# Overlapping-window attention, layer norm, top-two routed experts, second layer norm

A Trainium2 kernel in raw Bass, and a series of changes to it. Each change is traced through the code, then its result is given.

The first block runs 16 steps of 512 tokens, each with seven window units, and `all_steps` emits the same step sequence on every engine: two Python steps, a `Fori` loop, then four Python steps. The sync queue loads inputs and shuffles halves through DRAM, PE computes scores and outputs into PSUM, ACT does the exponentials and copies, and DVE and gpsimd do maxima, norms and routing. Counting semaphores order everything, with two-deep buffers selected by `par`. Two steps behind, each token's row is scattered into its experts' regions of `slots`, carrying a gate and a token number. A second block runs the experts over 512-row chunks and scatters to `results` by token number, and a third sums, normalises and stores.

## The inputs

The reference program's inputs, by name, type and shape:

~~~text
L0_attn_hidden_states: float32 [32, 256, 128]
L0_attn_Wq: float32 [128, 128]
L0_attn_bq: float32 [128]
L0_attn_Wk: float32 [128, 128]
L0_attn_bk: float32 [128]
L0_attn_Wv: float32 [128, 128]
L0_attn_bv: float32 [128]
L0_attn_Wo: float32 [128, 128]
L0_attn_bo: float32 [128]
L0_attn_pos_bias: float32 [16, 64, 64]
L0_ffn_router_w: float32 [8, 128]
L0_ffn_w_gate: float32 [8, 128, 256]
L0_ffn_w_up: float32 [8, 128, 256]
L0_ffn_w_down: float32 [8, 256, 128]
~~~

## The kernel

This version passes the check below. Parts that the changes do not touch are left out, as marked.

~~~python
from contextlib import ExitStack
import concourse.bass as bass
from concourse import mybir
F32 = mybir.dt.float32
F32R = mybir.dt.float32r
F16 = mybir.dt.float16
BF16 = mybir.dt.bfloat16
U32 = mybir.dt.uint32
I32 = mybir.dt.int32
ALU = mybir.AluOpType
ACT = mybir.ActivationFunctionType
AX_X = mybir.AxisListType.X
P = 128
B, S, DM = 32, 256, 128
H, W, STRIDE = 16, 64, 32
D = DM // H
E, HID = 8, 256
EPS = 1e-5
EULER = 2.718281828459045
SCALE = 1.0 / float(D) ** 0.5
STEPS = B // 2
TOK = 2 * S
TT = TOK // P
CHUNKS = B * S // TOK
N_TOK = B * S
TOP = 2
ROW = DM + 2
REGION = N_TOK + TOK
FULL = TOP * N_TOK // TOK
SPARE = E - 1
SLOT_CHUNKS = FULL + SPARE
AHEAD = 4
G = 4
C = 4
UNITS = [(0, 64), (128, 192), (256, 320), (384, 448), (32, 96), (288, 352), (160, 416)]
NU = len(UNITS)
SHARES = [(1.0, 0.5), (0.5, 0.5), (0.5, 1.0 / 3.0), (2.0 / 3.0, 1.0)]
HALF_UNITS = (4, 3)
def share(first_token):
    w = (first_token % S) // STRIDE
    return 0 if w == 0 else 3 if w == 6 else 2 if w == 5 else 1
def place(j, g):
    return 4 * g + j
def build(nc, x, wq, bq, wk, bk, wv, bv, wo, bo, bias, bias_t, rw_t, wg, wu, wd, out):
    x1_dram = nc.dram_tensor("x1_dram", (B * S, DM), F32, kind="Internal").ap()
    scratch = nc.dram_tensor("scratch", (2, 2, 4, C, D * G, TOK), F16, kind="Internal").ap()
    slots = nc.dram_tensor("slots", (E * REGION + SPARE * TOK, ROW), F32, kind="Internal").ap()
    results = nc.dram_tensor("results", (TOP * N_TOK + (E + SPARE) * TOK, DM), F32, kind="Internal").ap()
# ... lines 49 to 52 left out
    with ExitStack() as ctx:
        def sb(name, shape, dt=F32):
            return ctx.enter_context(nc.sbuf_tensor(name, shape, dt))
        def sem(name):
            return ctx.enter_context(nc.semaphore(name))
        bank = [ctx.enter_context(nc.psum_tensor(f"bank{i}", [P, 512], F32)) for i in range(2)]
        score_ps = ctx.enter_context(nc.psum_tensor("score_ps", [P, 2, 512], F32))
        scoret_ps = ctx.enter_context(nc.psum_tensor("scoret_ps", [P, 2, 512], F32))
        o_ps = ctx.enter_context(nc.psum_tensor("o_ps", [P, 512], F32))
        ctx_ps = ctx.enter_context(nc.psum_tensor("ctx_ps", [P, 512], F32))
# ... lines 63 to 82 left out
        def sb(name, shape, dt=F32):
            return attention.enter_context(nc.sbuf_tensor(name, shape, dt))
# ... lines 85 to 146 left out
        st_ready, exp_done, pv_done = sem("st_ready"), sem("exp_done"), sem("pv_done")
        recip_done, norm_done = sem("recip_done"), sem("norm_done")
        ctx_done, ctxt_ready, wo_ps = sem("ctx_done"), sem("ctxt_ready"), sem("wo_ps")
        res_done, stats_done, mv_done = sem("res_done"), sem("stats_done"), sem("mv_done")
# ... lines 151 to 157 left out
        gate_ps, up_ps, silu_done, h_done = sem("gate_ps"), sem("up_ps"), sem("silu_done"), sem("h_done")
        y_ps, scaled, result_out = sem("y_ps"), sem("scaled"), [sem("result_out0"), sem("result_out1")]
        final_in = [sem(f"final_in{n}") for n in range(AHEAD)]
        sum_done, acc_done = sem("sum_done"), sem("acc_done")
        stats2_done, mv2_done, ve2_done, rstd2_done, y_done, y_out = (
            sem(n) for n in ("stats2_done", "mv2_done", "ve2_done", "rstd2_done", "y_done", "y_out"))
        N_CONST = 8
        LINKS = 15
        def after(eng, semaphore, count):
            if not isinstance(count, int) or count > 0:
                eng.wait_ge(semaphore, count)
        def settle(eng):
            eng.nop(nofuse=True)
        def there(k):
            return not isinstance(k, int) or k < STEPS
        def routed(k):
            return not isinstance(k, int) or k > 1
        def all_steps(eng, step):
            step(0, 0, True, False)
            step(1, 1, False, False)
            with eng.Fori(1, STEPS // 2 - 2) as t:
                step(2 * t, 0, False, False)
                step(2 * t + 1, 1, False, False)
            for i in range(STEPS - 4, STEPS):
                step(i, i % 2, False, i == STEPS - 1)
        def maxt_at(n):
            return o_ps[0:HALF_UNITS[n] * H, 144 + n * P:144 + (n + 1) * P]
        def ranks_at(k):
            if isinstance(k, int) and k >= STEPS - 2:
                return score_ps[:, k % 2, 0:(TT + 1) * E]
            return bank[0][:, 0:(TT + 1) * E]
        def scatter(k):
            nc.gpsimd.wait_ge(chain, LINKS * (k + 1))
            settle(nc.gpsimd)
            nc.gpsimd.wait_ge(rows_made, k + 1)
            settle(nc.gpsimd)
            for c in range(TOP):
                for q in range(TT):
                    n = TT * c + q
                    nc.gpsimd.indirect_dma_start(slots, bass.IndirectOffsetOnAxis(ap=slot_at[:, n:n + 1], axis=0),
                                                 rows_sb[:, c, q, :], None).then_inc(scattered, 16)
        with nc.Block() as block:
            @block.sync
            def _(sp):
                for dst, src in ((w_q, wq), (w_k, wk), (w_v, wv), (w_o, wo)):
                    sp.dma_start(dst[:, :], src).then_inc(consts_in, 16)
                for dst, src in ((b_q, bq), (b_k, bk), (b_v, bv)):
                    sp.dma_start(dst[:, :], src.rearrange("(p a) -> p a", a=1)).then_inc(consts_in, 16)
                sp.dma_start(b_o[:, :], bo.rearrange("(a d) -> a d", a=1).to_broadcast([P, DM])).then_inc(consts_in, 16)
                def load(k, par):
                    after(sp, xt_ps, k)
                    settle(sp)
                    sp.dma_start(x_sb[:, par, :, :], x_steps[k]).then_inc(x_in, 16)
                def load_residual(k, par):
                    after(sp, res_done, k - 1)
                    settle(sp)
                    after(sp, xb_ready, k)
                    settle(sp)
                    sp.dma_start(xb_sb[:, par, :, :], x_steps[k]).then_inc(xb_in, 16)
# ... lines 217 to 221 left out
                def halves_out(k, par):
                    after(sp, s_stacked, 80 * (k - 1))
                    settle(sp)
                    after(sp, t_stacked, 80 * (k - 1))
                    settle(sp)
                    for n in range(2):
                        sp.wait_ge(halves, 4 * k + 2 * n + 2)
                        settle(sp)
                        for c in range(C):
                            part = c % 2 if n == 0 else c // 2
                            sp.dma_start(scratch[par, n, :, c, :, :], qk_hl[:, n, part, :]).then_inc(scratched, 16)
                    sp.wait_ge(scratched, 16 * 2 * C * (k + 1))
                    settle(sp)
# ... lines 235 to 245 left out
                def stacks_s(k, par):
                    after(sp, s_ready, NU * (k - 1))
                    settle(sp)
                    stacks(k, par, 0, s_stacked)
                def stacks_t(k, par):
                    after(sp, st_ready, NU * (k - 1))
                    settle(sp)
                    stacks(k, par, 1, t_stacked)
                def weights():
                    sp.dma_start(wgu_sb[:, :, 0:HID], wg.rearrange("e d h -> d e h")).then_inc(w_in, 16)
                    sp.dma_start(wgu_sb[:, :, HID:2 * HID], wu.rearrange("e d h -> d e h")).then_inc(w_in, 16)
                    sp.dma_start(wd_sb[:, :, :, :], wd.rearrange("e (n p) d -> p e n d", p=P)).then_inc(w_in, 16)
                def rows(k, n):
                    after(sp, st_ready, NU * k if n else NU * k - 3)
                    settle(sp)
                    sp.wait_ge(maxt_ready[n], k + 1)
                    settle(sp)
                    units = slice(4 * n * H, (4 * n + HALF_UNITS[n]) * H)
                    for a in range(2):
                        sp.dma_start(max_rows[a:a + 1, units, :],
                                     maxt_sb[n][:, 64 * a:64 * a + 64]).then_inc(rows_in[n], 16)
                def store(k, par):
                    sp.wait_ge(x1_done, k + 1)
                    settle(sp)
                    sp.dma_start(x1_steps[k], x1_sb[:, par, :, :]).then_inc(x1_out, 16)
                def step(i, par, first, last):
                    if there(i + 1):
                        stacks_t(i + 1, 1 - par)
                    if not first:
                        rows(i, 1)
                    if there(i + 3):
                        load(i + 3, 1 - par)
                    if there(i + 2):
                        halves_out(i + 2, par)
                        stacks_s(i + 2, par)
                    if there(i + 1):
                        load_residual(i + 1, 1 - par)
                        rows(i + 1, 0)
                    if not first:
                        store(i - 1, 1 - par)
                load(1, 1)
                load_residual(0, 0)
                halves_out(0, 0)
                stacks_s(0, 0)
                stacks_t(0, 0)
                load(2, 0)
                halves_out(1, 1)
                stacks_s(1, 1)
                sp.wait_ge(rows_cleared, 1)
                rows(0, 0)
                rows(0, 1)
                weights()
                sp.wait_ge(fill_made, 2)
                for n in range(SPARE):
                    at = E * REGION + n * TOK
                    sp.dma_start(slots[at:at + TOK, :].rearrange("(t p) c -> p t c", p=P), fill[:, n, :, :]).then_inc(filled, 16)
                all_steps(sp, step)
                store(STEPS - 1, 1)
                sp.wait_ge(x1_out, 16 * STEPS)
            @block.gpsimd
            def _(pool):
                count = [0]
                def link(ins):
                    count[0] += 1
                    ins.then_inc(made, 1)
                    pool.wait_ge(made, count[0])
                link(pool.memset(ident[:, :], 0.0))
                link(pool.affine_select(out=ident[:, :], in_=ident[:, :], compare_op=ALU.not_equal, fill=1.0, base=0,
                                        pattern=[[-1, P]], channel_multiplier=1))
                link(pool.memset(fold_f[:, :], 0.0))
                for base in (0, 64, -64):
                    link(pool.affine_select(out=fold_f[:, :], in_=fold_f[:, :], compare_op=ALU.not_equal, fill=1.0,
                                            base=base, pattern=[[-1, P]], channel_multiplier=1))
                link(pool.tensor_copy(fold[:, :], fold_f[:, :]))
                link(pool.memset(half[:, :], 1.0))
                link(pool.affine_select(out=half[:, :], in_=half[:, :], compare_op=ALU.is_ge, fill=0.0, base=0,
                                        pattern=[[1, P]], channel_multiplier=-64))
                link(pool.affine_select(out=half[:, :], in_=half[:, :], compare_op=ALU.is_ge, fill=0.0, base=63,
                                        pattern=[[-1, P]], channel_multiplier=64))
                pool.memset(minus_half[:, :], -0.5).then_inc(first_constants, 1)
                def add_bias(k, par):
                    pool.wait_ge(xb_in, 16 * (k + 1))
                    settle(pool)
                    pool.tensor_tensor(xb_sb[:, par, :, :], xb_sb[:, par, :, :],
                                       b_o[:, :].unsqueeze(1).to_broadcast([P, TT, P]), ALU.add).then_inc(xb_ready, 1)
                def split(k):
                    after(pool, scratched, 16 * 2 * C * k)
# ... lines 333 to 338 left out
                def norm(k, par):
                    pool.wait_ge(mv_done, k + 1)
                    settle(pool)
                    pool.tensor_scalar(ve[:, :], mean_var[:, :, 1], EPS, None, ALU.add).then_inc(ve_done, 1)
                    pool.wait_ge(ve_done, k + 1)
                    pool.tensor_tensor(rstd[:, :], ve[:, :], minus_half[:, :], ALU.pow).then_inc(rstd_done, 1)
# ... lines 345 to 351 left out
                def powers(k):
                    pool.wait_ge(neg_done, k + 1)
                    settle(pool)
                    pool.tensor_tensor(expo[:, :], euler[:, :], neg_top[:, :], ALU.pow).then_inc(expo_done, 1)
                def step(i, par, first, last):
                    if routed(i):
                        powers(i - 2)
                    if there(i + 2):
                        split(i + 2)
                    if not first:
                        norm(i - 1, 1 - par)
                    if there(i + 1):
                        add_bias(i + 1, 1 - par)
                    if routed(i):
                        scatter(i - 2)
                pool.wait_ge(first_constants, 1)
                pool.wait_ge(consts_in, 16 * N_CONST)
                split(0)
                link(pool.memset(diag[:, :, :, :], 0.0))
                for n, shares in enumerate(SHARES):
                    for q in range(4):
                        link(pool.tensor_scalar(diag[32 * q:32 * q + 32, q // 2, n, :], fold_f[32 * q:32 * q + 32, 0:64],
                                                shares[q % 2], None, ALU.mult))
                link(pool.iota(lane[:, :], pattern=[[1, E]], base=0, channel_multiplier=0,
                               allow_small_or_imprecise_dtypes=True))
                link(pool.iota(counts[:, 1, :], pattern=[[REGION, E]], base=0, channel_multiplier=0,
                               allow_small_or_imprecise_dtypes=True))
                link(pool.memset(ones[:, :], 1.0))
                link(pool.affine_select(out=tri[:, :], in_=ones[:, :], compare_op=ALU.is_gt, fill=0.0, base=0,
                                        pattern=[[1, P]], channel_multiplier=-1))
                link(pool.memset(member[:, :, :], 0.0))
                for c in range(TOP):
                    for q in range(TT):
                        link(pool.iota(rows_sb[:, c, q, DM + 1:DM + 2], pattern=[[0, 1]], base=TOP * P * q + c - TOP * TOK,
                                       channel_multiplier=TOP, allow_small_or_imprecise_dtypes=True))
                link(pool.memset(v_sb[:, :, :, :, :, :], 0.0))
                for a in range(2):
                    for par in range(2):
                        link(pool.memset(v_sb[64 * a:64 * a + 64, par, :, :, a, D:D + 1], 1.0))
                pool.memset(euler[:, :], EULER).then_inc(constants, 1)
                pool.wait_ge(constants, 1)
                add_bias(0, 0)
                split(1)
                pool.memset(fill[:, :, :, :], 0.0).then_inc(fill_made, 1)
                pool.wait_ge(fill_made, 1)
                pool.iota(fill[:, :, :, DM + 1], pattern=[[TOK, E], [P, TT]], base=TOP * N_TOK + E * TOK, channel_multiplier=1,
                          allow_small_or_imprecise_dtypes=True).then_inc(fill_made, 1)
                all_steps(pool, step)
                powers(STEPS - 2)
                norm(STEPS - 1, 1)
                scatter(STEPS - 2)
                powers(STEPS - 1)
                pool.wait_ge(filled, 16 * SPARE)
                pool.tensor_scalar(fill[:, :, :, DM + 1], fill[:, :, :, DM + 1], -float(E * TOK), None, ALU.add).then_inc(fill_made, 1)
            @block.scalar
            def _(act):
# ... lines 408 to 410 left out
                def xt_copy(k, par):
                    act.wait_ge(xt_ps, k + 1)
                    after(act, v_ps, 2 * (k - 1))
                    act.copy(xt_sb[:, par, :], bank[1][:, :]).then_inc(xt_ready, 1)
                def qk_copy(k):
                    for n, (b, s) in enumerate(((b_qs, SCALE), (b_k, 1.0))):
                        act.wait_ge(qk_ps, 2 * k + n + 1)
                        after(act, halves, 4 * k - 2 + 2 * n)
                        act.activation(qk_f[:, n, :], bank[n][:, :], ACT.Identity, bias=b[:, :], scale=s).then_inc(qk_copied, 1)
# ... lines 420 to 428 left out
                def x1_copy(k):
                    act.wait_ge(x1t_ps, k + 1)
                    act.copy(x1t_sb[:, :], bank[1][:, :]).then_inc(x1t_ready, 1)
# ... lines 432 to 439 left out
                def ctx_copy(k):
                    act.wait_ge(ctx_done, NU * (k + 1))
                    after(act, wo_ps, k)
                    act.activation(ctxt_sb[:, :], ctx_ps[:, :], ACT.Identity, bias=b_v[:, :], scale=1.0).then_inc(ctxt_ready, 1)
                def step(i, par, first, last):
                    for u in range(NU):
                        act.wait_ge(st_ready, NU * i + u + 1)
                        after(act, pv_done, NU * i + u - 1)
                        act.activation(prob[:, (par + u) % 2, :], scoret_ps[:, :, :].rearrange("p b c -> p (b c)"),
                                       ACT.Exp).then_inc(exp_done, 1)
                        if u == 0 and there(i + 2):
                            xt_copy(i + 2, par)
                        if u == 1 and not first:
                            ctx_copy(i - 1)
                        if u == 1 and there(i + 2):
                            qk_copy(i + 2)
                        if u == 3 and there(i + 1):
                            v_copy(i + 1, 1 - par, 0)
                        if u == 4 and there(i + 1):
                            v_copy(i + 1, 1 - par, 1)
                        if u == 4 and routed(i):
                            rows_copy(i - 2, par)
                        if u == 5 and not first:
                            x1_copy(i - 1)
# ... lines 464 to 475 left out
            def _(dve):
# ... lines 477 to 484 left out
                def maximum(k, par, v, ps=score_ps):
                    dve.wait_ge(s_ready, NU * k + v + 1)
                    dve.tensor_reduce(neg_max[:, par, v, :], ps[:, :, :].rearrange("p b (h k) -> p (b h) k", k=W),
                                      AX_X, ALU.max, negate=True).then_inc(max_done, 1)
                def max_copy(k, n):
                    dve.wait_ge(maxt_ps[n], k + 1)
                    after(dve, rows_in[n], 32 * k)
                    dve.tensor_copy(maxt_sb[n][:, :], maxt_at(n)).then_inc(maxt_ready[n], 1)
                def normalise(i, par, u):
# ... lines 494 to 499 left out
                    dve.tensor_tensor(o_sb[:, (par + u) % 2, :, :, :].rearrange("p a h d -> p h a d"), o[:, :, :, 0:D],
                                      recip[:, :, :].unsqueeze(3).to_broadcast([P, 8, 2, D]), ALU.mult).then_inc(norm_done, 1)
                def residual(k, par):
                    dve.wait_ge(wo_ps, k + 1)
                    dve.wait_ge(xb_ready, k + 1)
                    after(dve, x1_done, k)
                    dve.tensor_tensor(res[:, :, :], bank[0][:, :].rearrange("p (t d) -> p t d", t=TT), xb_sb[:, par, :, :],
                                      ALU.add).then_inc(res_done, 1)
                    dve.wait_ge(res_done, k + 1)
                    for t in range(TT):
# ... lines 510 to 516 left out
                def link(ins, k, n):
                    ins.then_inc(chain, 1)
                    dve.wait_ge(chain, LINKS * k + n)
                    settle(dve)
                def logit_copy(k):
                    dve.wait_ge(logit_ps, k + 1)
                    settle(dve)
                    link(dve.tensor_copy(logit[:, :, :], bank[1][:, 0:TT * E].rearrange("p (t e) -> p t e", t=TT)), k, 1)
                def top_two(k):
                    for t in range(TT):
                        last = dve.max(top[:, t, :], logit[:, t, :])
                    link(last, k, 2)
                    dve.tensor_scalar(neg_top[:, :].rearrange("p (t c) -> p t c", t=TT), top[:, :, 0:TOP], -1.0, None,
                                      ALU.mult).then_inc(neg_done, 1)
                    for t in range(TT):
                        last = dve.max_index(top_at[:, t, :], top[:, t, :], logit[:, t, :])
                    link(last, k, 3)
                    link(dve.tensor_copy(top_f[:, :, :], top_at[:, :, 0:TOP]), k, 4)
                    for c in range(TOP):
                        last = dve.tensor_tensor(pick[:, c, :, :], lane[:, :].unsqueeze(1).to_broadcast([P, TT, E]),
                                                 top_f[:, :, c:c + 1].to_broadcast([P, TT, E]), ALU.is_equal)
                    link(last, k, 5)
                    link(dve.tensor_tensor(member[:, 0:TT, :], pick[:, 0, :, :], pick[:, 1, :, :], ALU.add), k, 6)
                def gates(k):
                    dve.wait_ge(expo_done, k + 1)
                    settle(dve)
                    link(dve.tensor_scalar(expo1[:, :], expo[:, :], 1.0, None, ALU.add), k, 7)
                    link(dve.reciprocal(gate2[:, :, :].rearrange("p t c -> p (t c)"), expo1[:, :]), k, 8)
                    link(dve.scalar_tensor_tensor(out=gsum[:, :], in0=gate2[:, :, 0], scalar=1e-10, in1=gate2[:, :, 1],
                                                  op0=ALU.add, op1=ALU.add), k, 9)
                    link(dve.reciprocal(ginv[:, :], gsum[:, :]), k, 10)
                    after(dve, scattered, 16 * TOP * TT * k)
                    settle(dve)
                    last = dve.tensor_tensor(rows_sb[:, :, :, DM], gate2[:, :, :].rearrange("p t c -> p c t"),
                                             ginv[:, :].unsqueeze(1).to_broadcast([P, TOP, TT]), ALU.mult)
                    last = dve.tensor_scalar(rows_sb[:, :, :, DM + 1], rows_sb[:, :, :, DM + 1], float(TOP * TOK), None,
                                             ALU.add)
                    link(last, k, 11)
                def places(k, par):
                    dve.wait_ge(rank_ps, k + 1)
                    settle(dve)
                    ranks = ranks_at(k).rearrange("p (t e) -> p t e", t=TT + 1)
                    dve.tensor_tensor(slot_of[:, :, :], ranks[:, 0:TT, :],
                                      counts[:, 1 - par, :].unsqueeze(1).to_broadcast([P, TT, E]), ALU.add)
                    link(dve.tensor_tensor(counts[:, par, :], ranks[:, TT, :], counts[:, 1 - par, :], ALU.add), k, 12)
                    for c in range(TOP):
                        last = dve.tensor_tensor(picked[:, c, :, :], pick[:, c, :, :], slot_of[:, :, :], ALU.mult)
                    link(last, k, 13)
                    link(dve.tensor_reduce(slot_f[:, :], picked[:, :, :, :].rearrange("p c t e -> p (c t) e"), AX_X, ALU.add),
                         k, 14)
                    link(dve.tensor_copy(slot_at[:, :], slot_f[:, :]), k, 15)
                def step(i, par, first, last):
                    for u in range(NU):
                        if u == 0 and routed(i):
                            logit_copy(i - 2)
                        if u == 6 and routed(i):
                            places(i - 2, par)
                        if there(i + 1):
                            maximum(i + 1, 1 - par, u)
                        if u == 0 and not first:
                            normalise(i - 1, 1 - par, NU - 1)
                            max_copy(i, 1)
                        if u >= 1:
                            normalise(i, par, u - 1)
                        if u == 0 and routed(i):
                            top_two(i - 2)
                        if u == 2 and not first:
                            residual(i - 1, 1 - par)
                        if u == 4 and there(i + 1):
                            max_copy(i + 1, 0)
                        if u == 4 and routed(i):
                            gates(i - 2)
# ... lines 589 to 606 left out
            def _(pe):
# ... lines 608 to 610 left out
                def turn_x(k, par):
                    pe.wait_ge(x_in, 16 * (k + 1))
                    if isinstance(k, int) and k < 2:
                        after(pe, qk_copied, 2 * k)
                    elif isinstance(k, int) and k < 4:
                        pe.wait_ge(v_copied, 2 * k - 3)
                    else:
                        pe.wait_ge(chain, LINKS * (k - 4) + 1)
                    for t in range(TT):
                        last = pe.transpose(bank[1][:, t * P:(t + 1) * P], x_sb[:, par, t, :], ident[:, :])
                    last.then_inc(xt_ps, 1)
                def project_qk(k, par):
# ... lines 623 to 627 left out
                    for n, w in enumerate((w_q, w_k)):
                        pe.matmul(bank[n][:, :], w[:, :], xt_sb[:, par, :], start=True, stop=True).then_inc(qk_ps, 1)
                def turn_x1(k, par):
                    pe.wait_ge(x1_done, k + 1)
# ... lines 632 to 688 left out
                def bias_s(k, v, ps=score_ps, behind=0):
                    after(pe, max_done, NU * k + v - behind)
                    for n in range(2):
                        for a in range(2):
                            rows = slice(64 * a, 64 * a + 64)
                            pe.matmul(ps[rows, n, :], fold[:, rows], bias_hl[:, 0, n * 512:n * 512 + 512],
                                      start=True, stop=False, skip_group_check=True)
# ... lines 696 to 702 left out
                def scores(k, par, v, ps=score_ps):
                    if v == 0:
                        pe.wait_ge(s_stacked, 80 * (k + 1))
                    products(ps, par, v, 0, 1).then_inc(s_ready, 1)
# ... lines 707 to 719 left out
                def values(i, par, u):
                    n = NU * i + u
                    pe.wait_ge(exp_done, n + 1)
                    if u == 0:
                        pe.wait_ge(v_copied, 2 * (i + 1))
                    after(pe, norm_done, n)
                    if u == 0:
                        pe.wait_ge(maxt_ready[1], i + 1)
                    if u == 4:
                        pe.wait_ge(maxt_ready[0], min(i + 2, STEPS) if isinstance(i, int) else i + 2)
                    for h in range(H):
                        rows = slice(64 * (h % 2), 64 * (h % 2) + 64)
                        cols = slice(18 * (h // 2), 18 * (h // 2) + 18)
                        last = pe.matmul(o_ps[rows, cols], prob[:, (par + u) % 2, h * W:(h + 1) * W],
                                         v_sb[:, par, u, h, :, :].rearrange("p a d -> p (a d)"), start=True, stop=True)
                    last.then_inc(pv_done, 1)
                def context(i, par, u):
                    pe.wait_ge(norm_done, NU * i + u + 1)
                    if u == 0:
                        after(pe, ctxt_ready, i)
                    settle(pe)
                    for a in range(2):
                        t0 = UNITS[u][a]
                        for e in range(2):
                            rows = slice(64 * e, 64 * e + 64)
                            last = pe.matmul(ctx_ps[rows, t0:t0 + W],
                                             o_sb[:, (par + u) % 2, a, :, :].rearrange("p h d -> p (h d)"),
                                             diag[:, e, share(t0), :], start=(u == 0 and a == 0), stop=(u == NU - 1),
                                             skip_group_check=True)
                    last.then_inc(ctx_done, 1)
                def project_out(k):
                    pe.wait_ge(ctxt_ready, k + 1)
                    if there(k + 3):
                        pe.wait_ge(qk_copied, 2 * (k + 3) + 1)
                    else:
                        pe.wait_ge(chain, LINKS * (k - 2) + 12)
                    for t in range(TT):
                        last = pe.matmul(bank[0][:, t * P:(t + 1) * P], ctxt_sb[:, t * P:(t + 1) * P], w_o[:, :],
                                         start=True, stop=True)
                    last.then_inc(wo_ps, 1)
                def turn_maxima(k, par, n, before):
                    pe.wait_ge(max_done, NU * k + (NU if n else 4))
                    after(pe, maxt_ready[n], k)
                    settle(pe)
                    after(pe, norm_done, before)
                    settle(pe)
                    units = slice(4 * n, 4 * n + HALF_UNITS[n])
                    pe.transpose(maxt_at(n), neg_max[:, par, units, :].rearrange("p u h -> p (u h)"),
                                 ident[:, :]).then_inc(maxt_ps[n], 1)
                def step(i, par, first, last):
                    for u in range(NU):
                        bias_t(i, u)
                        scores_t(i, par, u)
                        if there(i + 1):
                            bias_s(i + 1, u)
                            scores(i + 1, 1 - par, u)
                        if u < 2 and not first:
                            context(i - 1, 1 - par, NU - 2 + u)
                        if u == 0 and not first:
                            turn_maxima(i, par, 1, NU * i - 1)
                            values(i - 1, 1 - par, NU - 1)
                        if u >= 2:
                            context(i, par, u - 2)
                        if u == 4 and there(i + 1):
                            turn_maxima(i + 1, 1 - par, 0, NU * i + 3)
                        if u >= 1:
                            values(i, par, u - 1)
                        if u == 0 and there(i + 2):
                            turn_x(i + 2, par)
                        if u == 1 and there(i + 2):
                            project_qk(i + 2, par)
                        if u == 2 and not first:
                            project_out(i - 1)
                        if u == 3 and there(i + 1):
                            project_v(i + 1, 1 - par, 0)
                        if u == 4 and there(i + 1):
                            project_v(i + 1, 1 - par, 1)
                        if u == 5 and not first:
                            turn_x1(i - 1, 1 - par)
                        if u == 5 and routed(i):
                            ranks(i - 2)
                        if u == 6 and not first:
                            logits(i - 1)
                for k in range(2):
                    turn_x(k, k)
                    project_qk(k, k)
                project_v(0, 0, 0)
                project_v(0, 0, 1)
                pe.wait_ge(dve_made, 2)
                for v in range(NU):
                    bias_s(0, v, (score_ps, scoret_ps)[v % 2], 1)
                    scores(0, 0, v, (score_ps, scoret_ps)[v % 2])
                turn_maxima(0, 0, 0, 0)
                pe.wait_ge(maxt_ready[0], 1)
                turn_maxima(0, 0, 1, 0)
                pe.wait_ge(constants, 1)
                all_steps(pe, step)
                context(STEPS - 1, 1, NU - 2)
                values(STEPS - 1, 1, NU - 1)
                ranks(STEPS - 2)
                context(STEPS - 1, 1, NU - 1)
                project_out(STEPS - 1)
                turn_x1(STEPS - 1, 1)
                logits(STEPS - 1)
                ranks(STEPS - 1)
        attention.close()
        def sb(name, shape, dt=F32):
            return ctx.enter_context(nc.sbuf_tensor(name, shape, dt))
        wgu_hi = sb("wgu_hi", [P, 2, 2 * HID], F32R)
        wgu_lo = sb("wgu_lo", [P, 2, 2 * HID], F32R)
        taken = sb("taken", [P, E])
        region = sb("region", [P, E])
        marks = sb("marks", [P, E, CHUNKS])
# ... lines 833 to 848 left out
        h_sb = sb("h_sb", [P, 2, 2, TOK])
        scaled_sb = sb("scaled_sb", [P, 2, TT, DM])
        result_at = [sb(f"result_at{n}", [P, TT], U32) for n in range(2)]
        with nc.Block() as block:
            def table_value(eng, table, s, largest):
                at = table[0:1, s:s + 1] if isinstance(s, int) else table[0:1, bass.ds(s, 1)]
                return eng.value_load(at, min_val=0, max_val=largest)
            def all_chunks(eng, chunk):
                chunk(0, 0, 0)
                chunk(1, 1, 0)
# ... lines 859 to 865 left out
            def _(sp):
# ... lines 867 to 871 left out
                sp.wait_ge(filled, 16 * (SPARE + E))
                sp.wait_ge(scattered, 16 * TOP * TT * STEPS)
                sp.wait_ge(tables, 1)
                def load(s, par):
                    after(sp, xt2_ps, s - 1)
                    settle(sp)
                    after(sp, meta_taken, s - 1)
                    settle(sp)
                    at = table_value(sp, first_at, s, E * REGION + (SPARE - 1) * TOK)
                    sp.dma_start(xin[:, par, :, :],
                                 slots[bass.ds(at, TOK), :].rearrange("(t p) c -> p t c", p=P)).then_inc(load_in[par], 16)
                def chunk(s, par, pair):
                    load(s, par)
                all_chunks(sp, chunk)
            @block.gpsimd
            def _(pool):
                pool.iota(region[:, :], pattern=[[REGION, E]], base=0, channel_multiplier=0,
                          allow_small_or_imprecise_dtypes=True).then_inc(table_at, 1)
                pool.iota(marks[:, :, :], pattern=[[0, E], [TOK, CHUNKS]], base=0, channel_multiplier=0,
                          allow_small_or_imprecise_dtypes=True).then_inc(table_at, 1)
                pool.iota(upto[:, :, :], pattern=[[1, E], [-1, E]], base=0, channel_multiplier=0,
                          allow_small_or_imprecise_dtypes=True).then_inc(table_at, 1)
                pool.iota(number[:, :, :], pattern=[[1, SLOT_CHUNKS], [0, E]], base=0, channel_multiplier=0,
                          allow_small_or_imprecise_dtypes=True).then_inc(table_at, 1)
                scatter(STEPS - 1)
                def chunk(s, par, pair):
                    pool.wait_ge(scaled, s + 1)
                    settle(pool)
                    for t in range(TT):
                        pool.indirect_dma_start(results, bass.IndirectOffsetOnAxis(ap=result_at[par][:, t:t + 1], axis=0),
                                                scaled_sb[:, par, t, :], None).then_inc(result_out[par], 16)
                all_chunks(pool, chunk)
                for par in range(2):
# ... lines 905 to 907 left out
                def high(s, par):
                    act.wait_ge(xt2_ps, s + 1)
                    after(act, up_ps, 2 * (s - 1))
                    settle(act)
                    act.copy(x_hi[:, par, :], bank[par][:, :]).then_inc(x_high, 1)
                def weights_high(s, par):
                    e = table_value(act, expert_at, s, E - 1)
                    after(act, up_ps, 2 * (s - 1))
                    settle(act)
                    act.copy(wgu_hi[:, par, :], wgu_sb[:, e, :]).then_inc(w_high, 1)
                def silu(s, hh):
                    act.wait_ge(gate_ps, 2 * s + hh + 1)
                    after(act, h_done, 2 * s + hh - 1)
                    act.activation(silu_sb[:, hh, :], (score_ps, scoret_ps)[hh][:, 0, :], ACT.Silu).then_inc(silu_done, 1)
# ... lines 922 to 937 left out
            def _(dve):
                done = [0]
                def link(ins):
                    done[0] += 1
                    ins.then_inc(made_tables, 1)
                    dve.wait_ge(made_tables, done[0])
# ... lines 944 to 1004 left out
                def chunk(s, par, pair):
                    after(dve, scaled, s - 1)
                    settle(dve)
                    dve.tensor_copy(meta[:, par, :, :], xin[:, par, :, DM:ROW]).then_inc(meta_taken, 1)
                    hidden(s, par, 0)
                    if not (isinstance(s, int) and s == SLOT_CHUNKS - 1):
# ... lines 1011 to 1020 left out
            def _(pe):
# ... lines 1022 to 1029 left out
                def gate_up(s, par, hh):
# ... lines 1031 to 1034 left out
                    for n, signal in ((0, gate_ps), (1, up_ps)):
# ... lines 1036 to 1038 left out
                        pe.matmul(out_ps, wgu_lo[:, par, cols], x_hi[:, par, :], start=False, stop=False)
                        pe.matmul(out_ps, wgu_hi[:, par, cols], x_hi[:, par, :], start=False, stop=True).then_inc(signal, 1)
                def down(s, par):
                    e = table_value(pe, expert_at, s, E - 1)
# ... lines 1043 to 1067 left out
        with nc.Block() as block:
            @block.sync
            def _(sp):
                def load(k, par):
                    after(sp, acc_done, k + 1 - AHEAD)
                    sp.dma_start(final_x[:, par, :, :], x1_steps[k]).then_inc(final_in[par], 16)
                    sp.dma_start(final_y[:, par, :, :, :], results_steps[k]).then_inc(final_in[par], 16)
                for k in range(CHUNKS):
                    load(k, k % AHEAD)
            @block.gpsimd
            def _(pool):
                def choices(k, buf):
                    pool.wait_ge(final_in[buf], 32 * (k // AHEAD + 1))
                    after(pool, y_done, k + 1 - AHEAD)
                    pool.tensor_tensor(total_sb[:, buf, :, :], final_y[:, buf, :, 0, :], final_y[:, buf, :, 1, :],
                                       ALU.add).then_inc(sum_done, 1)
                choices(0, 0)
                for k in range(CHUNKS):
# ... lines 1086 to 1088 left out
                    pool.wait_ge(mv2_done, k + 1)
                    pool.tensor_scalar(ve2[:, :], mv2[:, k % 2, :, 1], EPS, None, ALU.add).then_inc(ve2_done, 1)
                    pool.wait_ge(ve2_done, k + 1)
                    after(pool, y_done, k - 1)
                    pool.tensor_tensor(rstd2[:, k % 2, :], ve2[:, :], minus_half[:, :], ALU.pow).then_inc(rstd2_done, 1)
            @block.scalar
            def _(act):
                for k in range(CHUNKS):
                    act.wait_ge(y_done, k + 1)
                    after(act, y_out, 16 * k)
                    act.dma_start(out_steps[k], y_sb[:, k % 2, :, :]).then_inc(y_out, 16)
                act.wait_ge(y_out, 16 * CHUNKS)
            @block.vector
            def _(dve):
# ... lines 1103 to 1110 left out
                for k in range(CHUNKS):
                    par, buf = k % 2, k % AHEAD
                    dve.wait_ge(sum_done, k + 1)
                    dve.tensor_tensor(total_sb[:, buf, :, :], total_sb[:, buf, :, :], final_x[:, buf, :, :],
                                      ALU.add).then_inc(acc_done, 1)
                    dve.wait_ge(acc_done, k + 1)
                    for t in range(TT):
# ... lines 1118 to 1127 left out
def kernel(**inputs):
# ... lines 1129 to 1149 left out
    for name, v in arrays.items():
        v = np.ascontiguousarray(v)
        feeds[f"in_{name}"] = v
        args.append(nc.dram_tensor(f"in_{name}", v.shape, mb.dt.from_np(v.dtype), kind="ExternalInput").ap())
    args.append(nc.dram_tensor("out_0", (B, S, DM), mb.dt.float32, kind="ExternalOutput").ap())
# ... lines 1155 to 1158 left out
~~~

## The check

Each version is built for the chip and then run in the instruction-level simulator with its race detector on. The run must end, and the outputs must be finite and agree with the reference within bounds. A version can fail by a data race (a PSUM bank conflict among them), a semaphore race, a deadlock, NaN or inf, wrong values, a read of memory that it has not written, or a refusal by the build. The simulator fills memory that was never written with NaN and refuses most reads of bytes that still belong to an earlier tile.

## Change 1, to the kernel above

~~~diff
--- before.py
+++ after.py
@@ -173,9 +173,9 @@
         def routed(k):
             return not isinstance(k, int) or k > 1
         def all_steps(eng, step):
-            step(0, 0, True, False)
-            step(1, 1, False, False)
-            with eng.Fori(1, STEPS // 2 - 2) as t:
+            for i in range(4):
+                step(i, i % 2, i == 0, False)
+            with eng.Fori(2, STEPS // 2 - 2) as t:
                 step(2 * t, 0, False, False)
                 step(2 * t + 1, 1, False, False)
             for i in range(STEPS - 4, STEPS):
~~~

The change has `all_steps` emit steps 0 to 3 as straight-line Python steps on every engine and starts the `Fori` loop at 2 instead of 1. Two things are to be checked: whether the integer tests in `routed`, `after` and `turn_x` give steps 2 and 3 the waits they need, and whether the peeled steps, the loop and the tail cover every step once with matching parity.

`routed(2)` and `routed(3)` test 2 > 1 and 3 > 1, so the peeled steps emit `powers`, `gates`, `places` and `scatter` for tiles 0 and 1. `after` drops a wait only for an integer count of 0 or less, which a semaphore satisfies from the start. In `gates`, tile 0 has count 0 on `scattered`, and tile 1 waits for 128, the eight scatters of tile 0. Steps 2 and 3 call `turn_x(4, 0)` and `turn_x(5, 1)`. Both indices miss `k < 2` and `k < 4`, so PE waits for `chain` at 1 and 16, when `logit_copy(0)` and `logit_copy(1)` have read `bank[1]`. `ranks_at(0)` and `ranks_at(1)` stay on `bank[0]`, since both are below 14. The needed waits are all present.

`range(4)` gives steps 0 to 3 with `i % 2`, and `first` is true only at 0. `Fori(2, 6)` runs t = 2 to 5, which is steps 4 to 11, even ones with parity 0. The tail is 12 to 15. That is 16 steps, each once, in the same sequence on every engine, so all semaphore counts agree.

Verdict: it passes the check.

Result: the version passed the check.

## Change 2, to the kernel above

~~~diff
--- before.py
+++ after.py
@@ -382,7 +382,7 @@
                 link(pool.memset(member[:, :, :], 0.0))
                 for c in range(TOP):
                     for q in range(TT):
-                        link(pool.iota(rows_sb[:, c, q, DM + 1:DM + 2], pattern=[[0, 1]], base=TOP * P * q + c - TOP * TOK,
+                        link(pool.iota(rows_sb[:, c, q, DM + 1:DM + 2], pattern=[[0, 1]], base=TOP * P * q + c,
                                        channel_multiplier=TOP, allow_small_or_imprecise_dtypes=True))
                 link(pool.memset(v_sb[:, :, :, :, :, :], 0.0))
                 for a in range(2):
@@ -549,8 +549,9 @@
                     settle(dve)
                     last = dve.tensor_tensor(rows_sb[:, :, :, DM], gate2[:, :, :].rearrange("p t c -> p c t"),
                                              ginv[:, :].unsqueeze(1).to_broadcast([P, TOP, TT]), ALU.mult)
-                    last = dve.tensor_scalar(rows_sb[:, :, :, DM + 1], rows_sb[:, :, :, DM + 1], float(TOP * TOK), None,
-                                             ALU.add)
+                    if not (isinstance(k, int) and k == 0):
+                        last = dve.tensor_scalar(rows_sb[:, :, :, DM + 1], rows_sb[:, :, :, DM + 1], float(TOP * TOK), None,
+                                                 ALU.add)
                     link(last, k, 11)
                 def places(k, par):
                     dve.wait_ge(rank_ps, k + 1)
~~~

The change starts the token column of `rows_sb` without the `- TOP * TOK` offset and makes `gates` omit its `TOP * TOK` addition when `k` is a Python integer equal to 0. Two things are to be checked: whether `chain` still covers every write to `rows_sb` when the addition is omitted, and whether `gates` receives integer 0 for the first tile, so that its token numbers start at zero.

`gates(i - 2)` is called under `routed(i)`, which is false for steps 0 and 1. Step 2 comes from `eng.Fori(1, STEPS // 2 - 2)`, where `i` is `2 * t`, so `isinstance(k, int)` is false for the first tile. Both writes to `rows_sb` are therefore emitted, `link(last, k, 11)` sits on the second, and `chain` still covers them with 15 links.

The column starts at 2 * (128q + p) + c, which is 0 to 1023, and receives 1024 before the first scatter. Tile 0 carries 1024 to 2047, and tile 15 carries 16384 to 17407. After the subtraction of `float(E * TOK)`, the padding rows in `fill` start at `TOP * N_TOK`, 16384, with 512 numbers per expert, so experts 0 and 1 pad with those same numbers. `counts` places rows in arrival order, so an expert's last 512-row chunk normally holds tile 15's rows followed by padding.

The four `indirect_dma_start` calls of one `chunk` have no wait between them. The Trainium skill's page "DMA: Bandwidth & Descriptors" says only a completion semaphore orders DMAs. Two scatters into the same row of `results` race.

Verdict: it fails with a data race.

Result: the version failed with a data race.

~~~text
RaceCondition: Single-core race (core 0)
WRITE(results) without proper synchronization with prior op WRITE(results) that updates result_out1 to 96, but this WRITE only waited on result_out1 >= 64. Both are SDMA packets (numbered per (queue, engine) ring, over the whole run, in the order their producers registered them): prior is packet #141 on SWDGE queue 0 (qPoolDynamic) engine 9; current is packet #142 on SWDGE queue 0 (qPoolDynamic) engine 8: different SDMA engines of one queue, and nothing but a waited semaphore orders packets across engines. Remedy: wait the earlier DMA's semaphore before issuing the later one, or keep every pac [cut]
[cut]
~~~

## Change 3, to the kernel above

~~~diff
--- before.py
+++ after.py
@@ -284,7 +284,6 @@
                     if not first:
                         store(i - 1, 1 - par)
                 load(1, 1)
-                load_residual(0, 0)
                 halves_out(0, 0)
                 stacks_s(0, 0)
                 stacks_t(0, 0)
@@ -294,6 +293,7 @@
                 sp.wait_ge(rows_cleared, 1)
                 rows(0, 0)
                 rows(0, 1)
+                load_residual(0, 0)
                 weights()
                 sp.wait_ge(fill_made, 2)
                 for n in range(SPARE):
@@ -382,7 +382,7 @@
                 link(pool.memset(member[:, :, :], 0.0))
                 for c in range(TOP):
                     for q in range(TT):
-                        link(pool.iota(rows_sb[:, c, q, DM + 1:DM + 2], pattern=[[0, 1]], base=TOP * P * q + c - TOP * TOK,
+                        link(pool.iota(rows_sb[:, c, q, DM + 1:DM + 2], pattern=[[0, 1]], base=TOP * P * q + c,
                                        channel_multiplier=TOP, allow_small_or_imprecise_dtypes=True))
                 link(pool.memset(v_sb[:, :, :, :, :, :], 0.0))
                 for a in range(2):
@@ -549,8 +549,9 @@
                     settle(dve)
                     last = dve.tensor_tensor(rows_sb[:, :, :, DM], gate2[:, :, :].rearrange("p t c -> p c t"),
                                              ginv[:, :].unsqueeze(1).to_broadcast([P, TOP, TT]), ALU.mult)
-                    last = dve.tensor_scalar(rows_sb[:, :, :, DM + 1], rows_sb[:, :, :, DM + 1], float(TOP * TOK), None,
-                                             ALU.add)
+                    if not (isinstance(k, int) and k == 0):
+                        last = dve.tensor_scalar(rows_sb[:, :, :, DM + 1], rows_sb[:, :, :, DM + 1], float(TOP * TOK), None,
+                                                 ALU.add)
                     link(last, k, 11)
                 def places(k, par):
                     dve.wait_ge(rank_ps, k + 1)
@@ -757,11 +758,9 @@
                         last = pe.matmul(bank[0][:, t * P:(t + 1) * P], ctxt_sb[:, t * P:(t + 1) * P], w_o[:, :],
                                          start=True, stop=True)
                     last.then_inc(wo_ps, 1)
-                def turn_maxima(k, par, n, before):
+                def turn_maxima(k, par, n):
                     pe.wait_ge(max_done, NU * k + (NU if n else 4))
                     after(pe, maxt_ready[n], k)
-                    settle(pe)
-                    after(pe, norm_done, before)
                     settle(pe)
                     units = slice(4 * n, 4 * n + HALF_UNITS[n])
                     pe.transpose(maxt_at(n), neg_max[:, par, units, :].rearrange("p u h -> p (u h)"),
@@ -776,14 +775,14 @@
                         if u < 2 and not first:
                             context(i - 1, 1 - par, NU - 2 + u)
                         if u == 0 and not first:
-                            turn_maxima(i, par, 1, NU * i - 1)
                             values(i - 1, 1 - par, NU - 1)
+                            turn_maxima(i, par, 1)
                         if u >= 2:
                             context(i, par, u - 2)
-                        if u == 4 and there(i + 1):
-                            turn_maxima(i + 1, 1 - par, 0, NU * i + 3)
                         if u >= 1:
                             values(i, par, u - 1)
+                        if u == 4 and there(i + 1):
+                            turn_maxima(i + 1, 1 - par, 0)
                         if u == 0 and there(i + 2):
                             turn_x(i + 2, par)
                         if u == 1 and there(i + 2):
@@ -809,9 +808,9 @@
                 for v in range(NU):
                     bias_s(0, v, (score_ps, scoret_ps)[v % 2], 1)
                     scores(0, 0, v, (score_ps, scoret_ps)[v % 2])
-                turn_maxima(0, 0, 0, 0)
+                turn_maxima(0, 0, 0)
                 pe.wait_ge(maxt_ready[0], 1)
-                turn_maxima(0, 0, 1, 0)
+                turn_maxima(0, 0, 1)
                 pe.wait_ge(constants, 1)
                 all_steps(pe, step)
                 context(STEPS - 1, 1, NU - 2)
~~~

The change moves `load_residual(0, 0)` behind `rows(0, 1)`, drops the `rows_sb` start offset with an integer-0 skip in `gates`, and places `turn_maxima` after `values` without its `norm_done` wait. Two things are to be checked: whether the first tile's token numbers start at zero, and whether `halves_out(1, 1)` can finish while gpsimd's `add_bias(0, 0)`, ahead of `split(1)`, waits for `xb_in`.

`gates` first runs in step 2, inside the `Fori` loop, where `k` is an expression and the integer-0 test is false. The 1024 is added to every tile, so tile 0 would carry 1024 to 2047 and tile 15 would carry 16384 to 17407, the numbers that `fill` pads experts 0 and 1 with. This fault needs scattered rows, and the start-up does not get that far.

On the sync queue, `halves_out(1, 1)` waits first for `halves` at 4 + 2 = 6. `split(0)` accounts for 4, so `split(1)` must supply the rest. Gpsimd issues `add_bias(0, 0)` before `split(1)`, and `add_bias(0, 0)` waits for `xb_in` at 16. The first load that supplies it, `load_residual(0, 0)`, now stands behind `halves_out(1, 1)` on the sync queue. Sync waits for gpsimd and gpsimd waits for sync.

The unguarded `turn_maxima` against DVE's reads of `o_ps` is a further fault, but PE cannot pass `scores(1, 1, 0)`, which needs `s_stacked` at 160 from `stacks_s(1, 1)`, also behind the blocked call. The run deadlocks.

Verdict: it deadlocks.

Result: the version deadlocked.

~~~text
DeadlockException: Deadlock detected!
simulate(): machine quiescent with 50 timeline(s) still parked — deadlock:
  core 0 I-110: parked on SemWait { wait: SyncWait { sync_type: semaphore, id: 123, ant_name: Some("halves"), wait_mode: sem_ge_imm, wait_value: Some(6), wait_reg: None }, receive_overhead_ns: 0 }
  core 0 I-1239: parked on SemWait { wait: SyncWait { sync_type: semaphore, id: 139, ant_name: Some("st_ready"), wait_mode: sem_ge_imm, wait_value: Some(1), wait_reg: None }, receive_overhead_ns: 8 }
  core 0 I-1241: parked on DeviceAcquire { device: Engine { engine: Activation, component: WAIT_STAGE }, role: OTHER, parts: DeviceParts { mask: 65535, mode: 0 } }
[cut]
~~~
